# A change to a kernel

A Trainium2 kernel in raw Bass. Each change is traced through the code before it is run; then its result is given, and at the end why.

## The inputs

From the reference program:

~~~python
kernel_name = 'mk_flamingo_gated_d2_seqx_r8_5d1c3a'
~~~

The reference program's inputs, by name, type and shape:

~~~text
x: float32 [64, 64, 256]
ctx_2048: float32 [64, 64, 256]
g_xattn: float32 [2]
g_ffn: float32 [2]
L0_xattn_Wq: float32 [256, 256]
L0_xattn_bq: float32 [256]
L0_xattn_Wk: float32 [256, 256]
L0_xattn_bk: float32 [256]
L0_xattn_Wv: float32 [256, 256]
L0_xattn_bv: float32 [256]
L0_xattn_Wo: float32 [256, 256]
L0_xattn_bo: float32 [256]
L0_ffn_gate_w: float32 [16, 256]
L0_ffn_gate_b: float32 [16]
L0_ffn_w1: float32 [16, 176, 256]
L0_ffn_b1: float32 [16, 176]
L0_ffn_w2: float32 [16, 256, 176]
L0_ffn_b2: float32 [16, 256]
L0_ffn_w3: float32 [16, 176, 256]
L0_ffn_b3: float32 [16, 176]
L0_ffn_ws1: float32 [352, 256]
L0_ffn_bs1: float32 [352]
L0_ffn_ws2: float32 [256, 352]
L0_ffn_bs2: float32 [256]
L0_ffn_ws3: float32 [352, 256]
L0_ffn_bs3: float32 [352]
L1_xattn_w: float32 [256]
L1_xattn_u: float32 [256]
L1_ffn_gate_weight: float32 [64, 256]
L1_ffn_gate_up_weights: float32 [64, 256, 192]
L1_ffn_down_weights: float32 [64, 96, 256]
~~~

## The kernel

This version passes the check below. Parts that the changes do not touch are left out, as marked.

~~~python
from contextlib import ExitStack
import concourse.bass as bass
from concourse import mybir
F32 = mybir.dt.float32
BF16 = mybir.dt.bfloat16
I32 = mybir.dt.int32
U32 = mybir.dt.uint32
ALU = mybir.AluOpType
ACT = mybir.ActivationFunctionType
AX = mybir.AxisListType.X
P = 128
D = 256
# ... lines 13 to 17 left out
NG = NTOK // GS
# ... lines 19 to 32 left out
YB = 8
# ... lines 34 to 43 left out
VT = YB
# ... lines 45 to 53 left out
L0 = Layer("a", 16, 6, 176, 2, True)
L1 = Layer("b", 64, 8, 96, 1, False)
MT = max(L0.tiles, L1.tiles)
def flamingo(nc, x, ctxT, gates, wqkvT, bqkv, woT, bo, gate0T, gate0b, exp0, exp0b, sh1T, sh3T, sh2T, shb, bs2,
# ... lines 58 to 65 left out
    with ctx:
# ... lines 67 to 72 left out
        def sem(name):
            return ctx.enter_context(nc.semaphore(name))
# ... lines 75 to 82 left out
        before = sb("before", [P, P], BF16)
# ... lines 84 to 96 left out
        h_y = sb("h_y", [P, YB, D])
        e_xT = h_y[:].rearrange("p (s c a) d -> p s c (a d)", s=2, c=KC)
        ps = ctx.enter_context(nc.psum_tensor("ps", [P, 8, 512], F32))
# ... lines 100 to 168 left out
            h_oh = s_("h_oh", [P, HB, CH1])
            h_mw = s_("h_mw", [P, HB, 2, CH1])
            h_sum = s_("h_sum", [P, NB, HB, 2])
            h_xT = s_("h_xT", [P, 2, KC, P])
            h_sg = s_("h_sg", [P, 2, L0.H])
            h_h = s_("h_h", [P, 2, L0.H])
            h_hT = s_("h_hT", [P, 2, L0.NC, P])
            with ExitStack() as st1:
                s1 = sb_in(st1)
                s_b = s1("s_b", [P, CHOICES // 2 * D])
                s_x = s1("s_x", [P, 2, D])
                if nc.sbuf_base < g1_end:
                    s1("gap1", [P, (g1_end - nc.sbuf_base) // 4])
                w1_base = nc.sbuf_base
                w_all1 = s1("w_all1", [P, L1.E * L1.W])
                in_front = (nc.sbuf_top - big - w1_base) // (L1.W * 4)
            h_gu = s_("h_gu", [P, 2, 2 * L0.H])
            w_bias = s_("w_bias", [P, L0.E * 2 * L0.H])
            h_c = s_("h_c", [P, 2, L0.K * D])
            if nc.sbuf_base < g0_end:
                s_("gap", [P, (g0_end - nc.sbuf_base) // 4])
            w_all0 = s_("w_all0", [P, L0.E * L0.W])
            assert nc.sbuf_base <= nc.sbuf_top - big, (nc.sbuf_base, nc.sbuf_top - big)
        with ExitStack() as st:
            s_ = sb_in(st)
            s_("h_x", [P, NB, HB, RW])
            s_("routing", [P, (g1_end - nc.sbuf_base) // 4])
            w_n1 = s_("w_n1", [P, GT, D])
            w_wu = s_("w_wu", [P, 2 * KC])
            w_dec = s_("w_dec", [P, KC, GB, SEQ + 1])
            w_k = s_("w_k", [P, KC, GB, SEQ + 1])
            w_v = s_("w_v", [P, 2, KC, GS])
            w_o = s_("w_o", [P, KC, GB, SEQ + 1])
            minus = s_("minus", [P, P])
            w_a2 = s_("w_a2", [P, KC, GB, SEQ + 1])
            w_e2 = s_("w_e2", [P, KC, GB, SEQ + 1])
            w_ex = s_("w_ex", [P, KC, 2, GB, SEQ])
            w_ev = s_("w_ev", [P, GB, SEQ + 1])
            w_max = s_("w_max", [P, KC, GB, SEQ])
            w_p = s_("w_p", [P, KC, GB, SEQ + 1])
            w_q = s_("w_q", [P, KC, GB, SEQ + 1])
            w_n = s_("w_n", [P, KC, GB, SEQ])
            w_d = s_("w_d", [P, KC, GB, SEQ])
            w_m = s_("w_m", [P, GB, SEQ])
            w_y = s_("w_y", [P, KC, GB, SEQ])
            w_end = nc.sbuf_base
            k_a = s_("k_a", [P, GT, L0.K * D])
            assert nc.sbuf_base <= nc.sbuf_top - big, (nc.sbuf_base, nc.sbuf_top - big)
        with ExitStack() as st:
            s_ = sb_in(st)
            s_("h_x", [P, NB, HB, RW])
            c_a = s_("c_a", [P, GT, CHOICES * D])
            c_x = s_("c_x", [P, GT, D])
            assert nc.sbuf_base <= nc.sbuf_top - big
# ... lines 223 to 229 stand in the diff
        const_ready = sem("const_ready")
        tanh_done = sem("tanh_done")
        var_ready = sem("var_ready")
        std_ready = sem("std_ready")
        xn_ready = sem("xn_ready")
        tr_done = sem("tr_done")
        xT_ready = sem("xT_ready")
        ctx_in = [sem(f"ctx_in{s}") for s in range(2)]
        kv_done = sem("kv_done")
        kv_out = sem("kv_out")
        kv_st = [sem(f"kv_st{s}") for s in range(2)]
        q_done = sem("q_done")
        q_out = sem("q_out")
        q_st = sem("q_st")
        pad_zero = sem("pad_zero")
        kq_in = [sem(f"kq_in{s}") for s in range(2)]
        v_in = sem("v_in")
        sc_done = sem("sc_done")
        sub_done = sem("sub_done")
        exp_done = sem("exp_done")
        pt_done = sem("pt_done")
        pt_ready = sem("pt_ready")
        pv_done = sem("pv_done")
        o_done = sem("o_done")
        ot_done = sem("ot_done")
        ot_ready = sem("ot_ready")
        o_st = [sem(f"o_st{s}") for s in range(2)]
        o_in = [sem(f"o_in{s}") for s in range(2)]
        op_done = sem("op_done")
        d_in = sem("d_in")
        bo_in = sem("bo_in")
        gate_in = sem("gate_in")
        shared_in = sem("shared_in")
        void0_st = [sem(f"void0_st{s}") for s in range(2)]
        diag_zero = sem("diag_zero")
        front_free = sem("front_free")
        g_var = sem("g_var")
        g_std = sem("g_std")
        g_norm = sem("g_norm")
        g_tr = sem("g_tr")
        g_xT = sem("g_xT")
        g_logit = sem("g_logit")
        g_less = sem("g_less")
        g_exp = sem("g_exp")
        g_hot = sem("g_hot")
        g_rank = sem("g_rank")
        g_slot = sem("g_slot")
        tiles_done = sem("tiles_done")
        tiles_sum = sem("tiles_sum")
        sh_done = sem("sh_done")
        sh_silu = sem("sh_silu")
        sh_h = sem("sh_h")
        sh_z = sem("sh_z")
        sh_zu = sem("sh_zu")
        lay = {}
        for L in (L0, L1):
            n = L.name
            lay[n] = dict(
# ... lines 288 to 292 left out
                u_done=sem(f"u_done{n}"),
                b_done=sem(f"b_done{n}"),
                s_done=sem(f"s_done{n}"),
                h_done=sem(f"h_done{n}"),
                ht_done=sem(f"ht_done{n}"),
                ht_ready=sem(f"ht_ready{n}"),
                d_done=sem(f"d_done{n}"),
                y_done=sem(f"y_done{n}"),
                y_st=[sem(f"y_st{n}{s}") for s in range(YB)],
# ... lines 302 to 381 left out
        def results_landed(eng, L):
            for s in range(YB):
                eng.wait_ge(lay[L.name]["y_st"][s], 16 * (L.tiles // YB))
        @block.sync
        def _(sp):
# ... lines 387 to 499 left out
            def token_in(t):
                if t % GT == 0:
                    n = tiles_of_groups(L1, t // GT + 1)
                    for s in range(YB):
                        sp.wait_ge(lay["b"]["y_st"][s], 16 * ((n - s + YB - 1) // YB))
# ... lines 505 to 516 left out
            def slots(L):
# ... lines 518 to 521 left out
                if L is L1:
# ... lines 523 to 525 left out
                for m in range(max(n, max(load_at, default=0) + 1)):
# ... lines 527 to 531 left out
                    if L is L0 and nb <= m < nb + L1.tiles // VT:
# ... lines 533 to 586 left out
        def _(pool):
# ... lines 588 to 594 left out
                               base=0, channel_multiplier=1)
            pool.affine_select(out=before[:], in_=ones_h[:], pattern=[[1, P]], compare_op=ALU.is_gt, fill=0.0,
                               base=0, channel_multiplier=-1)
            def count(ap, pattern, base=0, step=0):
                pool.iota(ap, pattern=pattern, base=base, channel_multiplier=step,
                          allow_small_or_imprecise_dtypes=True)
            count(tile_no[:], [[1, MT]])
            count(lane[:], [[0, 1]], step=1)
            pool.memset(voids[:, :, D:D + CHOICES], -1.0)
            count(voids[:, :, RW - 1], [[P, VE]], base=NTOK * CHOICES, step=1)
            for L in (L0, L1):
                for k in range(4):
                    pool.memset(place[L.name][:, k:k + 1], float(1 << L.bits * k))
            count(tail[:, :, 1:CH1], [[P * CHOICES, NT], [1, CHOICES]], step=CHOICES)
            pool.drain().then_inc(const_ready, 4)
            pool.memset(k_diag[1][:], 0.0)
            pool.memset(v_diag[:], 0.0)
            pool.dma_start(void_d.rearrange("(n p) c -> p n c", p=P), voids).then_inc(void_in, 16)
            pool.wait_ge(void_in, 16)
            pool.memset(k_diag[0][:], 0.0)
            pool.drain().then_inc(diag_zero, 1)
            def default_copy(i):
                pool.dma_start(default_rows[i], default_tiles).then_inc(void_in, 16)
                pool.wait_ge(void_in, 16 * i + 32)
            for i in range(VOID_A):
                default_copy(i)
            end_stage(pool, "A")
            pool.wait_ge(tanh_done, 1)
            pool.wait_ge(bo_in, 16)
            pool.tensor_tensor(bo_row[:], bo_row[:], tgate[:, 0:1].to_broadcast([P, D]), ALU.mult)
            pool.drain()
            for t in range(0, NT, GT):
                pool.tensor_tensor(x_res[:, t:t + GT, :], x_res[:, t:t + GT, :],
                                   bo_row[:].unsqueeze(1).to_broadcast([P, GT, D]), ALU.add)
            for i in range(VOID_B):
                pool.wait_ge(sc_done, i + 1)
                default_copy(VOID_A + i)
            def numbers(L):
                count(r_l[L.name]["ie"][:], [[1, L.E]])
                pool.drain().then_inc(const_ready, 1)
            def dispatch(L):
                q = lay[L.name]
                for g in range(NG):
                    pool.wait_ge(g_slot, done[L.name] + g + 1)
                    if L is L0 and g >= 2:
                        voids_landed(pool, g)
                    for j in range(GT):
                        for k in range(L.K):
                            pool.indirect_dma_start(
                                xs_d[L.name], bass.IndirectOffsetOnAxis(ap=slot_of[:, g * GT + j, k:k + 1], axis=0),
                                h_x[:, g % NB, j, :], None).then_inc(q["row_st"][g % NB], 16)
            def experts(L):
                q = lay[L.name]
                def body(b):
# ... lines 649 to 655 stand in the diff
                for b in range(0, L.tiles // TD):
                    body(b)
            pool.wait_ge(sc_done, NG)
            numbers(L0)
            end_stage(pool, "B")
            dispatch(L0)
            experts(L0)
            wait_stage(pool, "H0")
            dispatch(L1)
            experts(L1)
            results_landed(pool, L1)
            wait_stage(pool, "I1")
        @block.tensor
        def _(pe):
            for L in (L0, L1):
                for name in ("t_done", "u_done", "ht_done", "d_done"):
                    pe.sem_inc(lay[L.name][name], 2)
            def transposes(g):
                pe.wait_ge(xn_ready, g + 1)
                if g:
                    pe.wait_ge(xT_ready, g)
                for j in range(GT):
                    for c in range(KC):
                        m = pe.transpose(ps[:, c, j * P:(j + 1) * P], n_x[:, g % 2, j, c * P:(c + 1) * P], ident[:])
                m.then_inc(tr_done, 1)
            def projection(j, src):
                for c in range(KC):
                    m = pe.matmul(ps[:, 2 + j, :], a_w[:, (j // KC) * KC + c, (j % KC) * P:(j % KC) * P + P],
                                  src[:, c, :], start=(c == 0), stop=(c == KC - 1))
                return m
            def keys_and_values(g):
                pe.wait_ge(ctx_in[g % 2], 16 * (g // 2) + 16)
                for j in range(2 * KC):
                    if g:
                        pe.wait_ge(kv_out, 2 * KC * (g - 1) + j + 1)
                    projection(j, a_ctx[:, g % 2]).then_inc(kv_done, 1)
            def queries(g):
                pe.wait_ge(xT_ready, g + 1)
                for j in range(KC):
                    if g:
                        pe.wait_ge(q_out, KC * (g - 1) + j + 1)
                    projection(2 * KC + j, a_xT[:, g % 2]).then_inc(q_done, 1)
            pe.wait_ge(const_ready, 4)
            pe.wait_ge(in_sem, 16 * n_load["A"])
            for g in range(3):
                keys_and_values(g)
            transposes(0)
            for g in range(NG):
                if g + 3 < NG:
                    keys_and_values(g + 3)
                if g + 1 < NG:
                    transposes(g + 1)
                queries(g)
            pe.drain().then_inc(stage_done, 1)
# ... lines 710 to 781 left out
                        m = pe.matmul(ps[:, logit_bank[L.name], j * L.E:(j + 1) * L.E], e_xT[:, g % 2, c, j * P:(j + 1) * P],
                                      gw[:, c, :], start=(c == 0), stop=(c == KC - 1))
                m.then_inc(g_logit, 1)
            def ranks(L, g):
                r_m = r_l[L.name]["m"]
                pe.wait_ge(g_hot, done[L.name] + g + 1)
                for j in range(GT):
                    part = ps[:, rank_bank[L.name], j * L.E:(j + 1) * L.E]
                    pe.matmul(part, before[:], r_m[:, j, :], start=True, stop=(j == 0))
                    for i in range(j):
                        pe.matmul(part, ones_h[:], r_m[:, i, :], start=False, stop=(i == j - 1))
                for j in range(GT):
                    m = pe.matmul(ps[:, rank_bank[L.name], GT * L.E:(GT + 1) * L.E], ones_h[:], r_m[:, j, :], start=(j == 0), stop=(j == GT - 1))
                m.then_inc(g_rank, 1)
            def experts_of_tiles(L, nth):
                pe.wait_ge(tiles_done, nth)
                pe.matmul(ps[:, 0, 0:L.tiles], ones_h[0:L.E, :], r_l[L.name]["acc_h"][0:L.E, 0:L.tiles],
                          start=True, stop=True).then_inc(tiles_sum, 1)
            def shared_up(g, q):
                n = 3 * g + q
                w = HSP[q]
                pe.wait_ge(sh_h, n + 1)
                if q == 1 and g:
                    pe.wait_ge(sh_zu, g)
                for k, wt in enumerate((e_w1, e_w3)):
                    for c in range(KC):
                        m = pe.matmul(ps[0:w, 4 + 2 * (n % 2) + k, :], wt[:, c, P * q:P * q + w],
                                      e_xT[:, g % 2, c, :], start=(c == 0), stop=(c == KC - 1))
                m.then_inc(sh_done, 1)
            def shared_down(g):
                pe.wait_ge(sh_h, 3 * g + 5)
                bank = 4 + 2 * (g % 2)
                for h in range(2):
                    for j in (2 * h, 2 * h + 1):
                        for q, w in enumerate(HSP):
                            m = pe.matmul(ps[:, bank + h, (j % 2) * D:(j % 2) * D + D],
                                          e_h[0:w, q, j * P:(j + 1) * P], e_w2[0:w, q, :],
                                          start=(q == 0), stop=(q == 2))
                    m.then_inc(sh_z, 1)
            results_back(NG - 2)
            pe.wait_ge(d_in, 16)
            pe.wait_ge(sub_done, NG)
            projected(0)
            results_of(NG - 1, True)
            turned(L0, 0)
            results_back(NG - 1)
            pe.wait_ge(gate_in, 32)
            logits(L0, 0, e_g0)
            projected(1)
            ranks(L0, 0)
            end_stage(pe, "B")
            turned(L0, 1)
            logits(L0, 1, e_g0)
            projected(2)
            ranks(L0, 1)
# ... lines 837 to 842 stand in the diff
                if g + 3 < NG:
# ... lines 844 to 851 stand in the diff
            def experts(L, w_all):
                q = lay[L.name]
                h1 = L.H // L.NC
                def tr(i, s, b):
                    nb = NB_OF[L.name]
                    if s % HB == 0:
                        pe.wait_ge(q["x_in"][i // HB % nb], 16 * (i // HB // nb) + 16)
                    for c in range(KC):
                        m = pe.transpose(ps[:, s % 2, c * P:(c + 1) * P],
                                         h_x[:, i // HB % nb, s % HB, c * P:(c + 1) * P], ident[:])
                    m.then_inc(q["t_done"], 1)
                def up(i, s, e):
                    pe.wait_ge(q["t_ready"], i + 3)
                    for c in range(KC):
                        m = pe.matmul(ps[:, 2 + s % 2, 0:2 * L.H], h_xT[:, s % 2, c, :],
                                      w_all[:, bass.ds(e * L.W + c * 2 * L.H, 2 * L.H)],
                                      start=(c == 0), stop=(c == KC - 1))
                    m.then_inc(q["u_done"], 1)
                def turn(i, s):
                    pe.wait_ge(q["h_done"], i + 3)
                    for j in range(L.NC):
                        m = pe.transpose(ps[0:h1, 4 + s % 2, j * P:(j + 1) * P],
                                         h_h[:, s % 2, j * h1:(j + 1) * h1], ident[:])
# ... lines 875 to 881 stand in the diff
                                      w_all[0:w, bass.ds(e * L.W + L.up0 + j * D, D)],
                                      start=(j == 0), stop=(j == L.NC - 1))
                    m.then_inc(q["d_done"], 1)
                last = [None] * 4
                def body(b, first):
                    known = list(last)
                    for s in range(TD):
                        j = TD * b + s
                        tr(j, s, b)
                        if not (first and s < 1):
                            up(j - 1, (s - 1) % TD, known[s + 3])
                        if s % 4 == 0:
                            known += four_experts(pe, L, TD // 4 * b + s // 4)
                        if not (first and s < 2):
                            turn(j - 2, (s - 2) % TD)
                        if not (first and s < 3):
                            down(j - 3, (s - 3) % TD, known[s + 1])
                    last[:] = known[TD:]
                pe.wait_ge(w_in, 16 * w_count[L.name])
                body(0, True)
                for b in range(1, L.tiles // TD):
                    body(b, False)
                n = L.tiles
                known = last
                up(n - 1, (n - 1) % TD, known[3])
                turn(n - 2, (n - 2) % TD)
                down(n - 3, (n - 3) % TD, known[1])
                turn(n - 1, (n - 1) % TD)
                down(n - 2, (n - 2) % TD, known[2])
                down(n - 1, (n - 1) % TD, known[3])
            experts(L0, w_all0)
            end_stage(pe, "H0")
            def last_choices_summed():
                pe.wait_ge(k_in, 16)
                pe.wait_ge(wk_yu, 2)
                for h in range(2):
                    for k in range(L0.K):
                        m = pe.matmul(ps[:, h, :], ident[:], k_a[:, 2 * h:2 * h + 2, k * D:(k + 1) * D],
                                      start=(k == 0), stop=(k == L0.K - 1))
                m.then_inc(k_done, 1)
            def differences(g, c):
                o_prev, o_now = w_o[:, c, :, 0:SEQ], w_o[:, c, :, 1:SEQ + 1]
                key, largest = w_k[:, c, :, 1:SEQ + 1], w_max[:, c]
                pe.wait_ge(wk_t, 2 * g + c + 1)
                for v, (a, b) in enumerate(((o_prev, o_now), (key, o_now), (o_prev, largest), (key, largest))):
                    n = 4 * (2 * g + c) + v
                    if n >= 3:
                        pe.wait_ge(wk_exp, n - 2)
                    pe.matmul(ps[:, spread[n % 3], :], ident[:], a, start=True, stop=False)
                    pe.matmul(ps[:, spread[n % 3], :], minus[:], b, start=False, stop=True).then_inc(wk_less, 1)
            def keys_turned(g):
                pe.wait_ge(wk_xn, g + 1)
                for j in range(GT):
                    for c in range(KC):
                        m = pe.transpose(ps[:, 4 + c, j * P:(j + 1) * P], w_n1[:, j, c * P:(c + 1) * P], ident[:])
# ... lines 937 to 948 left out
            for g in range(NG + 1):
# ... lines 950 to 961 left out
                if g:
                    ranks(L1, g - 1)
# ... lines 964 to 969 left out
        def _(act):
            act.sem_inc(ot_ready, 1)
            for s in range(2):
                act.sem_inc(o_st[s], 16)
            for L in (L0, L1):
                act.sem_inc(lay[L.name]["t_ready"], 2)
                act.sem_inc(lay[L.name]["ht_ready"], 2)
            act.sem_inc(lay["a"]["y_done"], YB)
# ... lines 978 to 1042 left out
                for s in range(2):
                    exponentials(2 * b + s, s)
                    results_out(2 * b + s - 2, s, b - 1)
                    exponentials_out(2 * b + s)
            def deviations(L, g):
                act.wait_ge(g_var, done[L.name] + g + 1)
                part = slice(g * GT, g * GT + GT)
                act.activation(rstd[:, part], mean_v[:, part], ACT.Sqrt).then_inc(g_std, 1)
            def turned(L, g):
                act.wait_ge(g_tr, done[L.name] + g + 1)
                for c in range(KC):
                    m = act.copy(e_xT[:, g % 2, c, :], ps[:, turn_bank[L.name] + c, :])
                m.then_inc(g_xT, 1)
            def exponentials_of(L, g):
                r_p = r_l[L.name]["p"]
                act.wait_ge(g_less, done[L.name] + g + 1)
                act.activation(r_p[:], r_p[:], ACT.Exp).then_inc(g_exp, 1)
            def shared_gate(g, q):
                n = 3 * g + q
                w = HSP[q]
                act.wait_ge(sh_done, n + 1)
                act.wait_ge(sh_h, n + 1)
                act.activation(e_sg[0:w, n % 2, :], ps[0:w, 4 + 2 * (n % 2), :], ACT.Silu, bias=e_b[0:w, q:q + 1])\
                   .then_inc(sh_silu, 1)
            results_out(NG - 2, 0, NG // 2 - 1)
            deviations(L0, 0)
            turned(L0, 0)
            results_out(NG - 1, 1, NG // 2 - 1)
            exponentials_of(L0, 0)
            end_stage(act, "B")
            def voids_in(g):
                if g >= 4:
                    voids_landed(act, g - 2)
                for i in range(voids_of(g), voids_of(g + 1)):
                    act.dma_start(default_rows[i], default_tiles).then_inc(void0_st[g % 2], 16)
            voids_in(2)
            deviations(L0, 1)
            turned(L0, 1)
            exponentials_of(L0, 1)
            voids_in(3)
            deviations(L0, 2)
            for g in range(NG):
                if g + 4 < NG:
                    voids_in(g + 4)
                for q in range(3):
                    shared_gate(g, q)
                if g + 2 < NG:
                    turned(L0, g + 2)
                if g + 3 < NG:
                    deviations(L0, g + 3)
                if g + 2 < NG:
                    exponentials_of(L0, g + 2)
            end_stage(act, "G0")
            def experts(L):
                q = lay[L.name]
# ... lines 1098 to 1104 stand in the diff
                    if L.bias:
# ... lines 1106 to 1117 stand in the diff
                    if t % GT == 0:
                        n = tiles_of_groups(L0, t // GT + 1)
                        for s in range(YB):
                            act.wait_ge(lay["a"]["y_st"][s], 16 * ((n - s + YB - 1) // YB))
                    if t >= 2:
                        act.wait_ge(t_done, t - 1)
                    act.dma_start(h_c[:, t % 2], y_tok[t // GT, :, t % GT, 0:L0.K * D]).then_inc(t_in[t % 2], 16)
                y_tok = y_d["a"][0:NTOK * CHOICES].rearrange("(g j p k) d -> g p j (k d)", j=GT, p=P, k=CHOICES)
                first_tokens = {step: t for t, step in sum_at["a"].items()} if L is L0 else {}
                def result(i):
                    s = i % TD
                    if i >= YB:
                        act.wait_ge(q["y_st"][s % YB], 16 * (i // YB))
                    act.wait_ge(q["ix_ready"], i // HB + 1)
                    act.wait_ge(q["d_done"], i + 3)
                    act.activation(h_y[:, s % YB, :], ps[:, 6 + s % 2, 0:D], ACT.Copy,
                                   scale=h_sum[:, s // HB, s % HB, 0:1]).then_inc(q["y_done"], 1)
                def body(b, first):
                    for s in range(TD):
                        j = TD * b + s
                        tr(j, s)
                        if L is L0 and j >= 4:
                            result(j - 4)
                        if not (first and s < 1):
                            gate(j - 1, (s - 1) % TD)
                        if not (first and s < 2):
                            turn(j - 2, (s - 2) % TD)
                        if j in first_tokens:
                            token_in(first_tokens[j])
                act.preload_act_table(ACT.Silu)
                for b in range(L.tiles // TD):
# ... lines 1149 to 1161 stand in the diff
                act.wait_ge(wk_var, n)
                act.activation(rstd[:, part], mean_v[:, part], ACT.Sqrt).then_inc(wk_std, 1)
            def scaled(g, dst):
                for j in range(GT):
                    t = g * GT + j
                    m = act.activation(dst[:, j, 0:D], x_res[:, t, :], ACT.Identity, bias=mean[:, t:t + 1],
                                       scale=rstd[:, t:t + 1])
                return m
            def keys_normalised(g):
                act.wait_ge(wk_scale, 2 if g == NG - 1 else 1)
                if g:
                    act.wait_ge(wk_tr, g)
                scaled(g, w_n1).then_inc(wk_xn, 1)
            def rows_normalised(g):
                act.wait_ge(g_scale, g + 1)
                scaled(g, h_x[:, g % NB]).then_inc(g_norm, 1)
            def keys_turned(g):
                act.wait_ge(wk_tr, g + 1)
                for c in range(KC):
                    m = act.copy(w_k[:, c, :, 1:SEQ + 1], ps[:, 4 + c, :].rearrange("p (b t) -> p b t", t=SEQ))
                m.then_inc(wk_k, 1)
            def decays(g, c):
                outs = (w_a2[:, c, :, 1:SEQ + 1], w_e2[:, c, :, 1:SEQ + 1], w_ex[:, c, 0], w_ex[:, c, 1])
                shifts = (w_wu[:, c:c + 1], None, None, w_wu[:, KC + c:KC + c + 1])
                for v in range(4):
                    n = 4 * (2 * g + c) + v
                    src = ps[:, spread[n % 3], :].rearrange("p (b t) -> p b t", t=SEQ)
                    act.wait_ge(wk_less, n + 1)
                    if shifts[v] is None:
                        act.activation(outs[v], src, ACT.Exp).then_inc(wk_exp, 1)
                    else:
                        act.activation(outs[v], src, ACT.Exp, bias=shifts[v]).then_inc(wk_exp, 1)
            key_deviations(1, slice(0, NT - GT))
            keys_normalised(0)
            keys_turned(0)
            act.wait_ge(wk_in, 48)
            for g in range(NG + 1):
                if g < NG:
                    decays(g, 0)
                    decays(g, 1)
                if g:
                    deviations(L1, g - 1)
                    rows_normalised(g - 1)
                    if g == 1:
                        results_landed(act, L0)
                    turned(L1, g - 1)
                    exponentials_of(L1, g - 1)
                if g == 3:
                    key_deviations(2, slice(NT - GT, NT))
                if g + 1 < NG:
                    keys_normalised(g + 1)
                    keys_turned(g + 1)
            end_stage(act, "M")
            experts(L1)
# ... lines 1216 to 1218 left out
        def _(dve):
            dve.sem_inc(sh_h, 2)
            dve.sem_inc(lay["b"]["y_done"], YB)
            for L in (L0, L1):
                dve.sem_inc(lay[L.name]["h_done"], 2)
# ... lines 1224 to 1349 left out
            def chosen_experts(L, g):
# ... lines 1351 to 1361 left out
                if L is L0:
# ... lines 1363 to 1370 left out
                if L is L0:
# ... lines 1372 to 1399 left out
            def slots_of(L, g):
# ... lines 1401 to 1472 left out
                dve.tensor_copy(tile_w[:, 0:n // 4], r["word"][0:1, 0:n // 4])
            def no_rows_yet(L):
                r = r_l[L.name]
                for ap in (r["cnt"][0], r["K"][0], r["end"][0], r["off"], r["lim"]):
                    dve.memset(ap[:], 0.0)
                dve.memset(r["base"][:], 1.0)
                if L.K < CHOICES:
                    dve.memset(h_x[:, :, :, D + CHOICES + L.K:D + 2 * CHOICES], 0.0)
            def attended(g):
                dve.wait_ge(op_done, g + 1)
                dve.scalar_tensor_tensor(group_of(g, x_res), ps[:, 0:2, :].rearrange("p a n -> p (a n)"),
                                         tgate[:, 0:1], group_of(g, x_res), ALU.mult, ALU.add)
                dve.drain()
                moments_of(g)
            def shared_gated(g, q):
                n = 3 * g + q
                w = HSP[q]
                dve.wait_ge(sh_silu, n + 1)
                dve.scalar_tensor_tensor(e_h[0:w, q, :], ps[0:w, 5 + 2 * (n % 2), :], e_b[0:w, 3 + q:4 + q],
                                         e_sg[0:w, n % 2, :], ALU.add, ALU.mult).then_inc(sh_h, 1)
            def shared_added(g):
                for h in range(2):
                    dve.wait_ge(sh_z, 2 * g + h + 1)
                    m = dve.tensor_tensor(e_z[:, h, :].rearrange("p (t d) -> p t d", t=2),
                                          ps[:, 4 + 2 * (g % 2) + h, :].rearrange("p (t d) -> p t d", t=2),
                                          e_bs2[:].unsqueeze(1).to_broadcast([P, 2, D]), ALU.add)
                m.then_inc(sh_zu, 1)
                dve.drain()
                x_now = group_of(g, x_res)
                dve.scalar_tensor_tensor(x_now, e_z[:].rearrange("p h d -> p (h d)"), tgate[:, 2:3], x_now,
                                         ALU.mult, ALU.add)
            no_rows_yet(L0)
            dve.wait_ge(tanh_done, 1)
            dve.wait_ge(const_ready, 5)
            attended(0)
            normalised_rows(L0, 0)
            normalised(NG - 1, 1, True)
            less_largest(L0, 0)
            dve.wait_ge(gate_in, 32)
            chosen_experts(L0, 0)
            slots_of(L0, 0)
            end_stage(dve, "B")
            attended(1)
            normalised_rows(L0, 1)
            less_largest(L0, 1)
            chosen_experts(L0, 1)
            slots_of(L0, 1)
            attended(2)
            normalised_rows(L0, 2)
            dve.wait_ge(shared_in, 16 * 5)
            for g in range(NG):
                for q in range(3):
                    shared_gated(g, q)
                if g + 3 < NG:
# ... lines 1527 to 1537 stand in the diff
            dve.drain().then_inc(front_free, 1)
            end_stage(dve, "G0")
            def experts(L):
                q = lay[L.name]
                nb = NB_OF[L.name]
                def compare(i):
                    slot = i // HB % nb
                    dve.wait_ge(q["x_in"][slot], 16 * (i // HB // nb) + 16)
                    dve.tensor_tensor(h_oh[:, :, 0:CHOICES], h_x[:, slot, :, D:D + CHOICES],
                                      tile_ef[:, bass.ds(i, HB)].unsqueeze(2).to_broadcast([P, HB, CHOICES]),
                                      ALU.is_equal)
                def pick(i):
                    dve.drain()
                    dve.tensor_tensor(h_mw[:], h_x[:, i // HB % nb, :, D + CHOICES:RW].rearrange("p j (v k) -> p j v k", v=2),
                                      h_oh[:].unsqueeze(2).to_broadcast([P, HB, 2, CH1]), ALU.mult)
                def place_of(m, nth):
                    dve.drain()
                    if L is L0 and nth >= NB:
                        dve.wait_ge(q["y_done"], YB + HB * (nth - 1))
                    dve.reduce_sum(h_sum[:, m].rearrange("p j v -> p (j v)"),
                                   h_mw[:].rearrange("p j v k -> p (j v) k"), AX)
                    dve.drain()
                    dve.tensor_copy(h_ix[:, HB * m:HB * m + HB], h_sum[:, m, :, 1]).then_inc(q["ix_ready"], 1)
                    dve.drain()
                def hidden(i, s, e):
                    if L.bias:
                        dve.wait_ge(q["u_done"], i + 3)
                        dve.tensor_tensor(h_gu[:, s % 2, :], ps[:, 2 + s % 2, 0:2 * L.H],
                                          w_bias[:, bass.ds(e * 2 * L.H, 2 * L.H)], ALU.add).then_inc(q["b_done"], 1)
                        for t, part in adds_at.get(i, []):
# ... lines 1568 to 1581 stand in the diff
                       .then_inc(q["y_done"], 1)
                adds_at = {}
                if L is L0:
                    for (t, part), j in place_a.items():
                        adds_at.setdefault(j, []).append((t, part))
                else:
                    for t, step in sum_at["b"].items():
                        for part in range(SUM_PARTS["b"]):
                            adds_at.setdefault(step + part, []).append((t, part))
                def first_add_token(t, part):
                    c = h_c[:, t % 2]
                    if part < 2:
                        half, three = slice(part * 384, part * 384 + 384), slice(768 + part * 384, 1152 + part * 384)
                        dve.wait_ge(t_in[t % 2], 16 * (t // 2) + 16)
                        dve.tensor_tensor(c[:, half], c[:, half], c[:, three], ALU.add)
                    elif part < 4:
                        dve.drain()
                        dve.tensor_tensor(c[:, 0:D], c[:, 0:D], c[:, (part - 1) * D:part * D], ALU.add)
                    elif part == 4:
                        dve.drain()
                        dve.scalar_tensor_tensor(x_res[:, t, :], c[:, 0:D], tgate[:, 2:3], x_res[:, t, :],
                                                 ALU.mult, ALU.add).then_inc(t_done, 1)
                    else:
                        dve.drain()
                        dve.bn_stats(stats[:, t, :], x_res[:, t, :])
                def add_token(t, part):
                    gate = tgate[:, 3:4]
                    x_t = s_x[:, t % 2, :]
                    if part < 2:
                        a = halves[part]
                        dve.wait_ge(s_in[part], 16 * t + 16)
                        dve.tensor_tensor(a[:, 0:2 * D], a[:, 0:2 * D], a[:, 2 * D:4 * D], ALU.add)
                    elif part == 2:
                        dve.drain()
                        dve.tensor_tensor(halves[0][:, 0:2 * D], halves[0][:, 0:2 * D], halves[1][:, 0:2 * D], ALU.add)
                    elif part == 3:
                        dve.drain()
                        dve.tensor_tensor(halves[0][:, 0:D], halves[0][:, 0:D], halves[0][:, D:2 * D], ALU.add)
                    else:
                        dve.wait_ge(sx_in, 16 * t + 16)
                        dve.drain()
                        dve.scalar_tensor_tensor(x_t, halves[0][:, 0:D], gate, x_t, ALU.mult, ALU.add)\
                           .then_inc(s_done, 1)
                last = [None] * 4
                def body(b, first):
                    known = last + [None] * TD
                    for s in range(TD):
                        j = TD * b + s
                        if not (first and s < 1):
                            hidden(j - 1, (s - 1) % TD, known[s + 3])
                        if L.bias and s % 4 == 0:
                            known[s + 4:s + 8] = four_experts(dve, L, TD // 4 * b + s // 4)
                        if L is L1 and not (first and s < 3):
                            used = TD // YB * b + (s - 3) // YB
                            result(j - 3, (s - 3) % TD, None if first and s < 3 + YB else used)
# ... lines 1637 to 1642 left out
                        if L is L1:
# ... lines 1644 to 1652 left out
                used = n // YB - 1
                if L is L1:
                    result(n - 3, (n - 3) % TD, used)
                hidden(n - 1, (n - 1) % TD, last[3])
                if L is L1:
                    result(n - 2, (n - 2) % TD, used)
                    result(n - 1, (n - 1) % TD, used)
                if L is L0:
# ... lines 1661 to 1754 left out
            for g in range(NG + 1):
                if g < NG:
                    exponents(g, 0)
                if g >= 2:
                    slots_of(L1, g - 2)
# ... lines 1760 to 1781 left out
                if g == NG:
                    slots_of(L1, g - 1)
# ... lines 1784 to 1844 left out
~~~

## The check

Each version is built for the chip and then run in the instruction-level simulator with its race detector on. The run must end, and the outputs must be finite and agree with the reference within bounds. A version can fail by a data race, a semaphore race, a deadlock, NaN or inf, wrong values, a read of memory that it has not written, or a refusal by the build. The simulator fills memory that was never written with NaN and refuses most reads of bytes that still belong to an earlier tile.

## Change 1, to the kernel above

~~~diff
--- before.py
+++ after.py
@@ -223,7 +223,6 @@
         free_first = -(-(w_end - w1_base) // (L1.W * 4))
         weight_parts = [(free_first, in_front), (0, free_first), (in_front, L1.E)]
         stage_done = sem("stage_done")
-        spacer = sem("spacer")
         in_sem = sem("in_sem")
         in_count = [0]
         x_in = [sem(f"x_in{q}") for q in range(4)]
@@ -649,7 +648,6 @@
                     for s in range(TD):
                         i = TD * b + s
                         pool.wait_ge(q["y_done"], i + YB + 1)
-                        pool.sem_inc(spacer, 1)
                         pool.indirect_dma_start(
                             y_d[L.name], bass.IndirectOffsetOnAxis(ap=h_ix[:, s:s + 1], axis=0),
                             h_y[:, s % YB, :], None).then_inc(q["y_st"][s % YB], 16)
@@ -837,6 +835,8 @@
             pe.wait_ge(shared_in, 16 * 5)
             for g in range(NG):
                 for q in range(3):
+                    if g and q == 2 and g + 1 < NG:
+                        ranks(L0, g + 1)
                     shared_up(g, q)
                 if g + 2 < NG:
                     turned(L0, g + 2)
@@ -844,8 +844,6 @@
                     projected(g + 3)
                 if g + 2 < NG:
                     logits(L0, g + 2, e_g0)
-                if g and g + 1 < NG:
-                    ranks(L0, g + 1)
                 shared_down(g)
             experts_of_tiles(L0, 1)
             end_stage(pe, "G0")
@@ -875,7 +873,6 @@
                     m.then_inc(q["ht_done"], 1)
                 def down(i, s, e):
                     pe.wait_ge(q["ht_ready"], i + 3)
-                    pe.wait_ge(q["y_done"], i + YB - 1)
                     for j in range(L.NC):
                         w = h1 + (1 if L.bias and j == 0 else 0)
                         m = pe.matmul(ps[:, 6 + s % 2, 0:D], h_hT[0:w, s % 2, j, :],
@@ -1098,7 +1095,6 @@
                 h1 = L.H // L.NC
                 def tr(i, s):
                     act.wait_ge(q["t_done"], i + 3)
-                    act.wait_ge(q["u_done"], i + 1)
                     act.copy(h_xT[:, s % 2].rearrange("p c n -> p (c n)"), ps[:, s % 2, 0:D])\
                        .then_inc(q["t_ready"], 1)
                 def gate(i, s):
@@ -1106,12 +1102,10 @@
                         act.wait_ge(q["b_done"], i + 1)
                     else:
                         act.wait_ge(q["u_done"], i + 3)
-                    act.wait_ge(q["h_done"], i + 1)
                     src = h_gu[:, s % 2, 0:L.H] if L.bias else ps[:, 2 + s % 2, 0:L.H]
                     act.activation(h_sg[:, s % 2, 0:L.H], src, ACT.Silu).then_inc(q["s_done"], 1)
                 def turn(i, s):
                     act.wait_ge(q["ht_done"], i + 3)
-                    act.wait_ge(q["d_done"], i + 1)
                     act.copy(h_hT[0:h1, s % 2, 0:L.NC, :].rearrange("p j n -> p (j n)"),
                              ps[0:h1, 4 + s % 2, 0:L.NC * P]).then_inc(q["ht_ready"], 1)
                 def token_in(t):
@@ -1149,13 +1143,15 @@
                     body(b, b == 0)
                 n = L.tiles
                 gate(n - 1, (n - 1) % TD)
+                if L is L0:
+                    result(n - 4)
                 turn(n - 2, (n - 2) % TD)
                 if L is L0:
-                    result(n - 4)
+                    result(n - 3)
                 turn(n - 1, (n - 1) % TD)
                 if L is L0:
-                    for i in range(n - 3, n):
-                        result(i)
+                    result(n - 2)
+                    result(n - 1)
             experts(L0)
             end_stage(act, "H0")
             def key_deviations(n, part):
@@ -1527,11 +1523,10 @@
                     attended(g + 3)
                 if g + 2 < NG:
                     less_largest(L0, g + 2)
-                if g and g + 1 < NG:
-                    slots_of(L0, g + 1)
                 shared_added(g)
                 if g + 2 < NG:
                     chosen_experts(L0, g + 2)
+                    slots_of(L0, g + 2)
                 if g + 3 < NG:
                     normalised_rows(L0, g + 3)
             tiles_of_experts(L0, 1)
@@ -1568,14 +1563,12 @@
                             first_add_token(t, part)
                         dve.drain()
                     src = h_gu[:, s % 2, L.H:2 * L.H] if L.bias else ps[:, 2 + s % 2, L.H:2 * L.H]
-                    dve.wait_ge(q["ht_done"], i + 1)
                     dve.wait_ge(q["s_done"], i + 1)
                     dve.tensor_tensor(h_h[:, s % 2, 0:L.H], src, h_sg[:, s % 2, 0:L.H], ALU.mult)\
                        .then_inc(q["h_done"], 1)
                 def result(i, s, used):
                     if used is not None:
                         dve.wait_ge(q["y_st"][s % YB], 16 * used)
-                        dve.sem_inc(spacer, 1)
                     dve.wait_ge(q["d_done"], i + 3)
                     dve.tensor_scalar(h_y[:, s % YB, :], ps[:, 6 + s % 2, 0:D],
                                       h_sum[:, s // HB, s % HB, 0:1], None, ALU.mult)\
~~~

### Trace

1. The diff, hunk by hunk.
 - `spacer` semaphore: its definition goes.
 - Pool `experts`: `pool.sem_inc(spacer, 1)` between the `y_done` wait and the scatter of `h_y` goes.
 - PE stage G0: `ranks(L0, g + 1)` moves from after `logits` to before `shared_up(g, 2)`. It touches `rank_bank`, `g_hot` and `g_rank`.
 - PE `down`: the wait on `y_done >= i + YB - 1` goes (banks 6 and 7).
 - ACT `tr`: the wait on `u_done >= i + 1` goes (`h_xT`).
 - ACT `gate`: `h_done >= i + 1` goes (`h_sg`).
 - ACT `turn`: `d_done >= i + 1` goes (`h_hT`).
 - ACT tail: the L0 results are interleaved with the last turns.
 - DVE stage G0: `slots_of` moves to follow `chosen_experts(L0, g + 2)`, now for group g+2.
 - DVE `hidden`: `ht_done >= i + 1` goes (`h_h`).
 - DVE `result`: the spacer increment goes.

2. Spacer. No printed wait names it. Does the Pool scatter need something between wait and DMA? `dispatch` already has `pool.wait_ge(g_slot, ...)` directly before an indirect DMA. In DVE `result` two waits now stand in a row, and ACT `result` already has up to three. Nothing is ordered by this semaphore.

3. `ranks` and `slots_of`: sets of groups. Old DVE: g=1..NG-2 gives slots 2..NG-1. New DVE: g=0..NG-3 gives slots 2..NG-1. PE ranks are still 2..NG-1 at g=1..NG-2. Groups 0 and 1 are done before the loop on both engines. Counts of `g_rank`, `g_hot` and `g_slot` keep their order.

4. Is there a cycle? DVE trip g-1 now blocks in `slots_of(g+1)` until PE runs `ranks(g+1)` in trip g.
 - PE before that: `shared_up(g,0)` has n=3g and waits `sh_h >= 3g+1`. `sh_h` starts at 2, so this is met by `shared_gated` number 3g-2, which is (g-1,1).
 - `shared_up(g,1)` waits `sh_h >= 3g+2`, met by (g-1,2), and `sh_zu >= g`, met by `shared_added(g-1)`. Both precede the slots on DVE.
 - `shared_up(g,2)` would need (g,0), which comes after the slots, but `ranks` now stands before it.
 - First trip: DVE 0 waits for ranks(2) in PE 1, reached with `sh_h` 5 and `sh_zu` 1. Last: DVE NG-3 waits for ranks(NG-1) in PE NG-2.
 - `ranks(g+1)` needs `g_hot` from `chosen_experts(g+1)`, in DVE trip g-1 just before. That needs exponentials of g+1, at the end of ACT trip g-1, behind `deviations(g+2)`, fed by `attended(g+2)` earlier in DVE trip g-1. No cycle.

5. PSUM for `ranks`. The numbers of `rank_bank`, `logit_bank` and `turn_bank` are left out. Before the write, `g_hot` for g+1 follows `less_largest(g+1)` and `attended(g+2)` on DVE, so logits and projection of the earlier trip have been read. The copies of `turned(g+1)` ended before `logits(g+1)`. After the write, the next PE user among turned, projected and logits is `turned(g+2)`. The body of PE's `turned` is left out. If it waits `g_norm` for that group, that comes from `normalised_rows(L0, g+2)`, placed after `slots_of(g+1)` in DVE trip g-1. Banks 4 to 7 are unlikely for ranks: the old position, after `shared_up(g,2)`, had only a `g_hot` wait and would already have overlapped shared results.

6. SBUF for the same move. `r_m` is one buffer. Is it overwritten by `chosen_experts(g+2)` while PE reads it for g+1? `slots_of(g+1)`, which consumes the ranks, now lies a trip earlier on DVE than `chosen_experts(g+2)`. The pair chosen then slots back to back already occurs for groups 0 and 1. Pool `dispatch` may start sooner, but keeps `voids_landed(pool, g)`. This closes.

7. `down`, L0. Bank 6+i%2 must have been read by `result(i-2)`. ACT at j=i+2 runs `result(j-4)` = result(i-2), then `turn(i)`. `down(i)` waits `ht_ready >= i+3`, the completion of turn(i). The ACT queue is strict FIFO, as the Trainium skill's PSUM page states. Tail: gate(n-1), result(n-4), turn(n-2), result(n-3), turn(n-1). So down(n-2) follows result(n-4), and down(n-1) follows result(n-3). In the old tail order result(n-3) came after turn(n-1); the moved lines supply this order.

8. `down`, L1. Results are on DVE, and at j=i+1 the order is hidden(i), then result(i-2). `ht_ready` for i gives only hidden(i), so the first chain is too short. On PE, however, `turn(i+1)` precedes `down(i)` at j=i+3 and waits `h_done >= i+4`. hidden(i+1) runs at DVE j=i+2, after result(i-2).
 - Tail: PE turn(n-2), down(n-3), turn(n-1), down(n-2), down(n-1).
 - down(n-3): hidden(n-2) follows result(n-5).
 - down(n-1) has no later turn, but turn(n-1) needs hidden(n-1), and DVE puts `result(n - 3)` before `hidden(n - 1)`. The last bank use is covered.

9. ACT `tr(i)` overwrites `h_xT[i%2]`, read by up(i-2). It waits `t_done >= i+3`, from PE tr(i) at j=i; up(i-2) was at j=i-1. The Trainium skill's TensorE page says matmuls start and complete in program order. Example i=5: up(3) at j=4, tr(5) at j=5. Covered.

10. ACT `gate(i)` overwrites `h_sg[i%2]`, read by hidden(i-2). L0: `b_done >= i+1` comes from the add inside hidden(i), behind hidden(i-2) on DVE. L1: `u_done >= i+3` comes from up(i) at PE j=i+1, after PE turn(i-2) at j=i, which waited `h_done >= i+1`. Tail: up(n-1) follows turn(n-3). Both branches hold.

11. ACT `turn(i)` overwrites `h_hT[i%2]`, read by down(i-2). PE runs down(i-2) at j=i+1 and turn(i) at j=i+2. In the tail down(n-3) precedes turn(n-1), and down(n-4) at j=n-1 precedes turn(n-2).

12. DVE `hidden(i)` overwrites `h_h[i%2]`, read by PE turn(i-2). `s_done >= i+1` comes from gate(i) at ACT j=i+1. ACT turn(i-2), at j=i, waited `ht_done >= i+1`, which is exactly the removed condition. For n-1, turn(n-3) precedes gate(n-1).

13. Tail of ACT, for deadlock. result(n-3) needs down(n-3), which PE reaches before turn(n-1) and which needs only ACT turn(n-3). result(n-2) needs down(n-2), behind PE turn(n-1), fed by gate(n-1) and hidden(n-1). `y_st` waits depend on Pool scatters of results eight earlier, already issued. No wait faces a later instruction of its own chain.

14. Weighing. Every removed wait is implied by a remaining chain, and the two moves match each other in set and order. The riskiest access is the L1 write of bank 6+i%2 by `down(i)` without `y_done`; PE's `pe.wait_ge(q["h_done"], i + 3)` in turn(i+1) closes it. Remaining doubt lies in the hidden bank numbers and the PE `turned` waits. The forecast is a pass.

Verdict before the run: it passes the check (chance of passing: 85 in 100).

### Result

The version passed the check.

## Why change 1 passed

A near version failed with a data race:

~~~text
PsumBankConflict: PSUM bank conflict (core 0): PE WRITE(ps) and the earlier Activation READ(ps) both use PSUM bank 6, partitions 0-31, and nothing orders them: the earlier instruction is Activation instruction #1042 and engine PE is only synchronized with Activation instructions through #1041.
Prior Instruction I-28571 : ACT Activation wait:S[d_donea]>=207 out=[dt.float32@h_y_1_set+1024:[[2048, 128], [1, 256]]] in=[dt.float32@ps_set+3072:[[4096, 128], [1, 256]], 0, dt.float32@h_sum_1_set+24:[[32, 128], [1, 1]], 0] func=ActivationFunctionType.Copy  update:S[y_donea]++1
[cut]
~~~

From that version to this one:

~~~diff
--- before.py
+++ after.py
@@ -836,4 +836,6 @@
             for g in range(NG):
                 for q in range(3):
+                    if g and q == 2 and g + 1 < NG:
+                        ranks(L0, g + 1)
                     shared_up(g, q)
                 if g + 2 < NG:
@@ -843,6 +845,4 @@
                 if g + 2 < NG:
                     logits(L0, g + 2, e_g0)
-                if g and g + 1 < NG:
-                    ranks(L0, g + 1)
                 shared_down(g)
             experts_of_tiles(L0, 1)
@@ -1144,11 +1144,13 @@
                 n = L.tiles
                 gate(n - 1, (n - 1) % TD)
+                if L is L0:
+                    result(n - 4)
                 turn(n - 2, (n - 2) % TD)
                 if L is L0:
-                    result(n - 4)
+                    result(n - 3)
                 turn(n - 1, (n - 1) % TD)
                 if L is L0:
-                    for i in range(n - 3, n):
-                        result(i)
+                    result(n - 2)
+                    result(n - 1)
             experts(L0)
             end_stage(act, "H0")
@@ -1522,9 +1524,8 @@
                 if g + 2 < NG:
                     less_largest(L0, g + 2)
-                if g and g + 1 < NG:
-                    slots_of(L0, g + 1)
                 shared_added(g)
                 if g + 2 < NG:
                     chosen_experts(L0, g + 2)
+                    slots_of(L0, g + 2)
                 if g + 3 < NG:
                     normalised_rows(L0, g + 3)
~~~

The riskiest removal is `pe.wait_ge(q["y_done"], i + YB - 1)` in `down`. It kept PE from rewriting bank 6 or 7 before `result(i - 2)` had read it. In the L0 loop body, ACT runs `result(j - 4)` before `turn(j - 2, ...)`, so `ht_ready >= i + 3` implies that read, by ACT's strict FIFO (skill page). The old tail broke this order: `turn(n - 2, ...)` came before `result(n - 4)`, and `turn(n - 1, ...)` before `result(n - 3)`.

The near version had that tail without the wait. Its message names an ACT read of bank 6 waiting `S[d_donea]>=207`. Since `result` waits `i + 3`, i = 204. The `h_sum` offset 24 gives s = 12 and the `h_y` offset 1024 gives slot 4, which fits `result(n - 4)` with n = 208. PE was synchronized only through #1041, likely `turn(n - 2)`, and the read is #1042. The PE writer is cut off, likely `down(206)`. In the original kernel its wait was y_done >= 213: the initial 8 plus results 0 to 204.

The passing tail places `result(n - 4)` before `turn(n - 2, ...)` and `result(n - 3)` before `turn(n - 1, ...)`. The rule, two engines on one bank and quadrant must be ordered, is in the message and the PSUM page.

On a chip. No chip run of this version is shown, and a pass in the simulator leaves that open.

The trace in hindsight. The forecast was right. Step 7 decided it: it derives `ht_ready >= i+3` for the body and the tail, and names both moved results. Step 8 closes L1 correctly through `h_done >= i+4`.

One wording is false. Step 13 says down(n-3) "needs only ACT turn(n-3)". PE first runs up(n-1) and turn(n-2), which wait t_ready >= n+2 and h_done >= n+1. Both are fed by earlier ACT and DVE work, so no cycle arises.

The recounts in steps 4, 9, 10, 11 and 12 hold. Step 5 rested on unprinted bank numbers and the PE `turned` body, and its view of banks 4 to 7 was a guess. The pass settles those doubts for the simulator only.

To carry over. When a direct wait before a PSUM bank is rewritten is removed because a later increment on the reader's in-order engine implies it, check that the read precedes that increment in the unrolled tail as well as in the loop body.
